# A change to a kernel

A Trainium2 kernel in raw Bass. Each change is traced through the code before it is run; then its result is given, and at the end why.

## The inputs

From the reference program:

~~~python
kernel_name = 'mk_prb_d1_jaxref_r8_80b134'
~~~

The reference program's inputs, by name, type and shape:

~~~text
L0_attn_x: float32 [4, 1024, 128]
L0_attn_wq: float32 [128, 128]
L0_attn_bq: float32 [128]
L0_attn_wk: float32 [128, 128]
L0_attn_bk: float32 [128]
L0_attn_wv: float32 [128, 128]
L0_attn_bv: float32 [128]
L0_attn_wo: float32 [128, 128]
L0_attn_bo: float32 [128]
L0_ffn_norm_scale: float32 [128]
L0_ffn_gate_w: float32 [32, 128]
L0_ffn_gate_b: float32 [32]
L0_ffn_w1: float32 [32, 256, 128]
L0_ffn_b1: float32 [32, 256]
L0_ffn_w2: float32 [32, 128, 128]
L0_ffn_b2: float32 [32, 128]
~~~

## The kernel

This version passes the check below. Parts that the changes do not touch are left out, as marked.

~~~python
from contextlib import ExitStack
import concourse.bass as bass
from concourse import mybir
F32 = mybir.dt.float32
BF16 = mybir.dt.bfloat16
I32 = mybir.dt.int32
U32 = mybir.dt.uint32
ALU = mybir.AluOpType
ACT = mybir.ActivationFunctionType
AX = mybir.AxisListType
P = 128
D = 128
BATCHES = 4
SEQ = 1024
TOKENS = BATCHES * SEQ
TILES = TOKENS // P
BT = SEQ // P
E = 32
K = 4
CAP = TOKENS + P
SLOT_TILES = 160
ROW = D + 2
DEST, WEIGHT = D, D + 1
# ... lines 24 to 29 stand in the diff
UNSEEN = -1.0e30
LIMIT, ALPHA = 7.0, 1.702
EPS = 1e-5
# ... lines 33 to 40 stand in the diff
PT_AT = [0, 2, 4, 6, 8, 9, 10, 11, 12]
def layer(nc, x, wqkv, bq, bk, bv, wo, bo, norm_scale, gate_wT, gate_b, experts, b2, out):
    slots = nc.dram_tensor("slots", [DUMMY + P, ROW], F32).ap()
    parts = nc.dram_tensor("parts", [TOKENS * K, D], F32).ap()
    plan_dram = nc.dram_tensor("plan", [2 * P, 2], I32).ap()
    ctx = ExitStack()
    with ctx:
        def sb(name, shape, dt=F32):
            return ctx.enter_context(nc.sbuf_tensor(name, shape, dt))
        def sem(name):
            return ctx.enter_context(nc.semaphore(name))
        xs = sb("xs", [P, TILES, D])
        wqkv_s = sb("wqkv_s", [P, 3, D])
        wo_s = sb("wo_s", [P, D])
        wvo_s = sb("wvo_s", [P, D])
        bias_s = sb("bias_s", [P, 4])
# ... lines 57 to 59 left out
        gate_raw = sb("gate_raw", [P, E])
        gate_s = sb("gate_s", [P, E])
        b2_s = sb("b2_s", [E + 1, D])
        ident = sb("ident", [P, P])
        earlier = sb("earlier", [P, P], BF16)
        ones_bf = sb("ones_bf", [P, P], BF16)
        ones2 = sb("ones2", [P, 2])
        iota_e = sb("iota_e", [P, E])
        iota_i = sb("iota_i", [P, E], I32)
        ident_bf = sb("ident_bf", [P, P], BF16)
        unseen = sb("unseen", [P, 2 * P], BF16)
        cap_mask = sb("cap_mask", [P, P])
        extra = sb("extra", [P, 1])
        id_i = sb("id_i", [P, SPREAD], I32)
        ids = sb("ids", [P, SPREAD])
        tile_no_i = sb("tile_no_i", [P, 2], I32)
        tile_no = sb("tile_no", [P, 2])
        pad_rows = sb("pad_rows", [P, ROW])
        bnst = sb("bnst", [P, BT, 6])
# ... lines 79 to 87 stand in the diff
        rs_b = sb("rs_b", [P, BT])
        xnT = sb("xnT", [P, SEQ])
        qT = sb("qT", [P, SEQ])
        kT = sb("kT", [P, SEQ])
        v = sb("v", [P, BT, D])
        lg = sb("lg", [P, BT, E])
        mx = sb("mx", [P, BT, 8])
        mi = sb("mi", [P, BT, 8], U32)
        dlt = sb("dlt", [P, BT, K])
        ex = sb("ex", [P, BT, K])
        esum = sb("esum", [P, BT])
        erec = sb("erec", [P, BT])
        wk = sb("wk", [P, BT, K])
        idxf = sb("idxf", [P, BT, K])
        elg = sb("elg", [P, BT, E])
# ... lines 103 to 120 left out
        nt_i = sb("nt_i", [P, E], I32)
        nt_s = sb("nt_s", [P, E], I32)
# ... lines 123 to 131 left out
        plan = sb("plan_s", [P, 2, 2], I32)
        plan_row = sb("plan_row", [1, 4 * P], I32)
        pad_at = sb("pad_at", [P, E], I32)
        wx = sb("wx", [P, U, WCOLS])
        xg = sb("xg", [P, U, ROW])
# ... lines 137 to 148 left out
        big = ctx.enter_context(nc.psum_tensor("big", [P, 2, 1024], F32))
        mid = ctx.enter_context(nc.psum_tensor("mid", [P, 2, 512], F32))
        o_ps_t = ctx.enter_context(nc.psum_tensor("o_ps_t", [P, 512], F32))
# ... lines 152 to 154 left out
        x_loaded = [sem(f"x_loaded{b}") for b in range(BATCHES)]
        const_loaded = sem("const_loaded")
        pool_const = sem("pool_const")
# ... lines 158 to 174 left out
        tile_in = [sem(f"tile_in{u}") for u in range(U)]
        xg_ps, xg_done, h_ps, g_done = sem("xg_ps"), sem("xg_done"), sem("h_ps"), sem("g_done")
        b1p_done, l_done, sl_done, hw_done = sem("b1p_done"), sem("l_done"), sem("sl_done"), sem("hw_done")
        y_ps, y_done = sem("y_ps"), sem("y_done")
# ... lines 179 to 186 left out
        def upto(eng, s, n):
            if not isinstance(n, int) or n > 0:
                eng.wait_ge(s, n + 1)
        def bcast(ap, shape):
            return ap.broadcast_to(shape)
        @block.sync
        def _(sp):
            x_v = x.rearrange("(i p) d -> p i d", p=P)
            sp.dma_start(xs[:, 0:BT, :], x_v[:, 0:BT, :]).then_inc(x_loaded[0], 16)
            sp.dma_start(wqkv_s[:], wqkv).then_inc(const_loaded, 16)
            sp.dma_start(bias_s[:, 0:1], bq).then_inc(const_loaded, 16)
            sp.dma_start(bias_s[:, 1:2], bk).then_inc(const_loaded, 16)
            sp.dma_start(bias_s[:, 2:3], norm_scale).then_inc(const_loaded, 16)
            sp.dma_start(gate_raw[:], gate_wT).then_inc(const_loaded, 16)
            sp.dma_start(gate_b_b[:], gate_b.partition_broadcast(P)).then_inc(const_loaded, 16)
            sp.dma_start(bias_s[:, 3:4], bv).then_inc(const_loaded, 16)
# ... lines 203 to 208 stand in the diff
                for g in range(2):
                    sp.wait_ge(scattered[g], 16 * HALF * (c + 1))
                    sp.sem_inc(pay_free, 1)
            sp.wait_ge(planned, PLAN)
            sp.dma_start(plan_dram.rearrange("(q p) c -> p q c", p=P), plan[:]).then_inc(plan_out, 16)
            sp.wait_ge(pool_const, PAD_READY)
            sp.dma_start(slots[DUMMY:DUMMY + P, :], pad_rows[:]).then_inc(padded, 16)
            sp.wait_ge(plan_out, 16)
            sp.dma_start(plan_row[:], plan_dram.rearrange("(a n) c -> a (n c)", a=1)).then_inc(plan_back, 16)
            pad_reg = [sp.alloc_register(f"pad_reg{n}") for n in range(PADS)]
            with sp.Fori(0, E // PADS) as t:
                sp.reg_load(pad_reg, pad_at[0:1, bass.ds(t * PADS, PADS)])
                for r in pad_reg:
                    sp.dma_start(slots[bass.ds(sp.snap(r, min_val=0, max_val=DUMMY - P), P), :], pad_rows[:])\
# ... lines 223 to 244 stand in the diff
            out_v = out.rearrange("(i p) d -> p i d", p=P)
            n_chunks = TILES // CH
            for q in range(n_chunks + LB - 1):
                if q < n_chunks:
                    if q >= LB:
                        sp.wait_ge(summed, 3 * (q - LB) + 1)
                    sp.dma_start(yl[:, q % LB].rearrange("p i k d -> p i (k d)"),
                                 parts_v[:, q * CH:(q + 1) * CH, :]).then_inc(sum_in[q % LB], 16)
                k = q - LB + 1
                if k >= 0:
                    sp.wait_ge(summed, 3 * k + 3)
                    sp.dma_start(out_v[:, k * CH:(k + 1) * CH, :], xs[:, k * CH:(k + 1) * CH, :]).then_inc(stored, 16)
            sp.wait_ge(stored, 16 * n_chunks)
        @block.gpsimd
        def _(pool):
            made = [0]
            def const(ins, then=True):
                made[0] += 1
                ins.then_inc(pool_const, 1)
                if then:
                    pool.wait_ge(pool_const, made[0])
            const(pool.memset(ident[:], 0.0))
            const(pool.affine_select(out=ident[:], in_=ident[:], compare_op=ALU.not_equal, fill=1.0, base=0,
                                     pattern=[[-1, P]], channel_multiplier=1), False)
            const(pool.memset(ident_bf[:], 0.0))
            const(pool.affine_select(out=ident_bf[:], in_=ident_bf[:], compare_op=ALU.not_equal, fill=1.0, base=0,
                                     pattern=[[-1, P]], channel_multiplier=1), False)
            const(pool.memset(ones_bf[:], 1.0))
            const(pool.affine_select(out=earlier[:], in_=ones_bf[:], compare_op=ALU.is_gt, fill=0.0, base=0,
                                     pattern=[[1, P]], channel_multiplier=-1), False)
            const(pool.iota(iota_i[:], [[1, E]], base=0, channel_multiplier=0), False)
            const(pool.iota(id_i[:], [[K * P, BT], [1, K]], base=0, channel_multiplier=K), False)
            const(pool.iota(tile_no_i[:], [[P, 2]], base=0, channel_multiplier=1), False)
            const(pool.memset(cap_mask[:], 3.0e38))
            const(pool.affine_select(out=cap_mask[:], in_=cap_mask[:], compare_op=ALU.is_ge, fill=MASKED, base=-2,
                                     pattern=[[1, P]], channel_multiplier=-1), False)
            const(pool.memset(unseen[:], 0.0))
            const(pool.affine_select(out=unseen[:], in_=unseen[:], compare_op=ALU.is_ge, fill=UNSEEN, base=-2,
                                     pattern=[[1, 2 * P]], channel_multiplier=-1), False)
            const(pool.memset(vs_pad[:], 0.0), False)
            const(pool.memset(bv_last[:], 0.0), False)
            const(pool.memset(extra[:], float(SEQ - P)))
            const(pool.affine_select(out=extra[:], in_=extra[:], compare_op=ALU.is_ge, fill=0.0, base=-(P - 2),
                                     pattern=[[0, 1]], channel_multiplier=1), False)
            const(pool.memset(pad_rows[:], 0.0), False)
            const(pool.memset(one_row[:], 1.0))
            const(pool.iota(pad_rows[:, DEST:DEST + 1].bitcast(I32), [[0, 1]], base=NOWHERE, channel_multiplier=0))
            assert made[0] == PAD_READY
            slot_limit = pool.to_reg(DUMMY - 1)
            part_limit = pool.to_reg(TOKENS * K - 1)
            with pool.Fori(0, BATCHES) as c:
                for g in range(2):
                    upto(pool, pay_done, BT * c + 4 * g + 4)
                    pool.sem_inc(pool_go, 1)
                    upto(pool, route, ROUTE * c + POS_AT[g])
                    pool.sem_inc(pool_go, 1)
                    for n in range(HALF * g, HALF * g + HALF):
                        pool.indirect_dma_start(slots, bass.IndirectOffsetOnAxis(pos[:, n:n + 1], 0),
                                                pay[:, n, :], None, bounds_check=slot_limit, oob_is_err=False)\
                            .then_inc(scattered[g], 16)
            with pool.Fori(0, SLOT_TILES // U) as it:
                for u in range(U):
                    upto(pool, y_done, it * U + u + 1)
                    pool.sem_inc(pool_go, 1)
                    pool.indirect_dma_start(parts, bass.IndirectOffsetOnAxis(xg[:, u, DEST:DEST + 1].bitcast(U32), 0),
# ... lines 310 to 312 left out
        def _(pe):
            pe.wait_ge(const_loaded, 16 * NCONST)
            pe.wait_ge(pool_const, PAD_READY)
            pe.wait_ge(dve_const, DVE_CONST)
            head_start(pe, xnT_ps, lg_ps, qk_ps, v_ps, rank_ps, s_ps, pt_ps, o_ps, vs_ps, ct_ps, b2_ps, xg_ps, h_ps, y_ps)
            def rows_T(r):
                upto(pe, pt_done, 12 * r - 10)
                for g in range(2):
                    upto(pe, xn_done, BT * r + 4 * (g + 1))
                    for j in range(4):
                        last = pe.transpose(mid[:, g, P * j:P * j + P], xn[:, 4 * g + j, :], ident[:])
                    last.then_inc(xnT_ps, 1)
            def logits(r):
                upto(pe, xnT_done, 2 * r + 2)
                upto(pe, route, ROUTE * r - ROUTE + RANKS_READ)
                for j in range(BT):
                    last = pe.matmul(lg_ps_v[:, j, :], xnT[:, P * j:P * j + P], gate_s[:], start=True, stop=True)
                last.then_inc(lg_ps, 1)
            def ranks(r):
                upto(pe, route, ROUTE * r + MEMBER)
                pe.matmul(rank_ps_v, ones_bf[:], bcast(seen[:].unsqueeze(1), [P, BT, E]), start=True, stop=False)
                for j in range(BT - 1):
                    pe.matmul(rank_ps_v[:, j + 1:BT, :], ones_bf[:],
                              bcast(member[:, j, :].unsqueeze(1), [P, BT - 1 - j, E]), start=False, stop=False)
                pe.matmul(rank_ps_v, earlier[:], member[:], start=False, stop=True).then_inc(rank_ps, 1)
            def comb_T(c):
                upto(pe, route, ROUTE * c + COMB)
                for g in range(2):
                    upto(pe, p_done, BT * c + 3 + g)
                    for j in range(4):
                        last = pe.transpose(big[:, g, 512 + P * j:512 + P * j + P], comb[:, 4 * g + j, :], ident[:])
                    last.then_inc(ct_ps, 1)
            def expert_bias(c):
                for g in range(2):
                    upto(pe, ct_done, 2 * c + g + 1)
                    for j in range(4):
                        last = pe.matmul(big[:, g, 512 + P * j:512 + P * j + P],
                                         combT[:, P * (4 * g + j):P * (4 * g + j + 1)], b2_s[:], start=True, stop=True)
                    last.then_inc(b2_ps, 1)
            def project_qk(r, g):
                for w in range(2):
                    if g == 0:
                        upto(pe, b2_added, 2 * r - 1 + w)
                    else:
                        upto(pe, qk_done, 4 * r + 1 + w)
                    pe.matmul(big[:, w, 512:1024], wqkv_s[:, w, :], xnT[:, 512 * g:512 * g + 512],
                              start=True, stop=True).then_inc(qk_ps, 1)
            def project_v(r):
                for g in range(2):
                    upto(pe, pt_done, 12 * r - 12 + (PT_AT[4], 12)[g])
                    for j in range(4):
                        last = pe.matmul(mid[:, 1 - g, P * j:P * j + P],
                                         xnT[:, P * (4 * g + j):P * (4 * g + j + 1)], wvo_s[:],
                                         start=True, stop=True)
                    last.then_inc(v_ps, 1)
            def scores(c, i):
# ... lines 369 to 374 left out
                for a in range(0, w, 512):
                    n = min(512, w - a)
                    last = pe.matmul(big[:, i % 2, a:a + n], qT[:, P * i:P * i + P],
                                     kT[:, P * i + a:P * i + a + n], start=True, stop=(a > 0 or i == BT - 1))
                if i < BT - 1:
                    last = pe.matmul(big[:, i % 2, 0:2 * P], ident_bf[:], unseen[:], start=False, stop=True)
                last.then_inc(s_ps, 1)
            def transpose_probs(c, i, r):
# ... lines 383 to 387 left out
                if i == 1 and r is not None:
                    upto(pe, xnT_done, 2 * r + 2)
                nb = BT - i
                for m in range((nb + 3) // 4):
                    for j in range(4 * m, min(nb, 4 * m + 4)):
                        last = pe.transpose(mid[:, m, P * (j % 4):P * (j % 4) + P],
                                            prob[:, i % 2, P * j:P * j + P], ident[:])
                    last.then_inc(pt_ps, 1)
            def sum_values(c):
                upto(pe, acc_done, BT * c)
                for j in range(BT - 1):
                    last = pe.matmul(o_ps_t[:, 0:2], v[:, j, :], ones2[:], start=(j == 0), stop=(j == BT - 2))
                last.then_inc(vs_ps, 1)
            def values(c, i):
# ... lines 402 to 407 left out
                for j in range(nb):
                    last = pe.matmul(o_ps_t[:, 0:D], probT[:, i % 2, P * j:P * j + P], v[:, i + j, :],
                                     start=(j == 0), stop=(j == nb - 1 and i < BT - 1))
                if i == BT - 1:
                    last = pe.matmul(o_ps_t[:, 0:D], vs_pad[:], ident[:], start=False, stop=True)
                last.then_inc(o_ps, 1)
            def attend(c, r):
                for i in range(BT):
                    transpose_probs(c, i, r)
                    if i == 0 and r is None:
                        upto(pe, route, ROUTE * BATCHES)
# ... lines 419 to 427 left out
                    if r is not None:
                        if i == 0:
                            rows_T(r)
                        if i == 1:
                            logits(r)
                        if i == RANK_STEP:
                            ranks(r)
                        if i in (6, 7):
                            project_qk(r, i - 6)
                    if i >= 1:
                        values(c, i - 1)
                values(c, BT - 1)
                if r is not None:
                    project_v(r)
                    scores(r, 0)
                    scores(r, 1)
            pe.matmul(o_ps_t[:, 0:D], wqkv_s[:, 2, :], wo_s[:], start=True, stop=True)
# ... lines 445 to 455 stand in the diff
                attend(c, c + 1)
            attend(BATCHES - 1, None)
            def tile_T(it, u):
                n = it * U + u
                pe.wait_ge(tile_in[u], 32 * it + 32)
                upto(pe, xg_done, n - 1 if u >= 1 else it * U)
                pe.transpose(big[:, u % 2, 0:P], xg[:, u, 0:D], ident[:]).then_inc(xg_ps, 1)
            def tile_H(it, u):
                n = it * U + u
                upto(pe, xg_done, n + 1)
                upto(pe, l_done, n - 1 if u >= 1 else it * U)
                pe.matmul(big[:, u % 2, 512:512 + P], wx[:, u, 0:D], xgT[:, u % 2, :], start=True, stop=True)
                pe.matmul(big[:, u % 2, 512 + P:512 + 2 * P], wx[:, u, D:2 * D], xgT[:, u % 2, :],
                          start=True, stop=True).then_inc(h_ps, 1)
            def tile_Y(it, u):
                n = it * U + u
                upto(pe, hw_done, n + 1)
                upto(pe, y_done, n - 1 if u >= 1 else it * U)
                pe.matmul(mid[:, u % 2, 0:D], hw[:, u % 2, :], wx[:, u, 2 * D:3 * D],
# ... lines 475 to 495 stand in the diff
            act.wait_ge(dve_const, DVE_CONST)
            head_start(act, v_done, vs_done, xnT_done, rs_done, tt_done, qk_done, ex_done, pay_done, p_done, pt_done, ct_done, xg_done, sl_done, y_done)
            def rows_T(r):
                for g in range(2):
                    upto(act, xnT_ps, 2 * r + g + 1)
                    act.copy(xnT[:, 512 * g:512 * g + 512], mid[:, g, :]).then_inc(xnT_done, 1)
            def row_scales(r):
                act.copy(rs_b[:], stat[:, 2, bass.ds(r * BT, BT)]).then_inc(rs_done, 1)
            def rms_rows(r):
                upto(act, rs_done, r + 1)
                upto(act, pay_done, BT * r)
                for j in range(BT):
                    act.activation(tt[:, j, :], xn[:, j, :], ACT.Copy, scale=rs_b[:, j:j + 1]).then_inc(tt_done, 1)
            def payload(r, g, free):
                if free is not None:
# ... lines 511 to 515 left out
            def top_exp(r):
                upto(act, route, ROUTE * r + DLT)
# ... lines 518 to 524 left out
            def qk(c, g, w):
                upto(act, qk_ps, 4 * c + 2 * g + w + 1)
                act.activation((qT, kT)[w][:, 512 * g:512 * g + 512], big[:, w, 512:1024], ACT.Identity,
                               bias=(bq_scaled[:, 0:1], bias_s[:, 1:2])[w], scale=(SCALE, 1.0)[w]).then_inc(qk_done, 1)
# ... lines 529 to 549 left out
            def attend(c, r):
                for i in range(BT):
                    if i + 1 < BT:
                        exps(c, i + 1)
                    if i == 3 and r is not None:
# ... lines 555 to 560 left out
                    if r is not None:
# ... lines 562 to 571 left out
                if r is not None:
                    v_in(r)
                    exps(r, 0)
                    payload(r, 1, 2 * c + 2)
            rows_T(0)
            row_scales(0)
            rms_rows(0)
            for g in range(2):
                for w in range(2):
                    qk(0, g, w)
            v_in(0)
            top_exp(0)
            payload(0, 0, None)
            payload(0, 1, None)
            exps(0, 0)
            with act.Fori(0, BATCHES - 1) as c:
                attend(c, c + 1)
            attend(BATCHES - 1, None)
            def tile_X(it, u):
                n = it * U + u
                upto(act, xg_ps, n + 1)
                upto(act, h_ps, n - 1 if u >= 1 else it * U)
                act.activation(xgT[:, u % 2, :], big[:, u % 2, 0:P], ACT.Copy, scale=bias_s[:, 2:3]).then_inc(xg_done, 1)
            def tile_S(it, u):
                n = it * U + u
                upto(act, g_done, n + 1)
                upto(act, hw_done, n - 1 if u >= 1 else it * U)
                act.activation(sl[:, u % 2, :], hg[:, u % 2, :], ACT.Silu, scale=ALPHA).then_inc(sl_done, 1)
            def tile_E(it, u):
                n = it * U + u
# ... lines 602 to 632 stand in the diff
            dve.wait_ge(dve_const, n_const[0])
            const(dve.memset(comb[:, :, E:E + 1], 1.0))
            n_stat = [0]
            def stat_step(ins, wait=True):
                n_stat[0] += 1
# ... lines 638 to 653 stand in the diff
                    for j in range(BT):
                        stat_step(dve.bn_stats(bnst[:, j, :], xs[:, b * BT + j, :]), j == BT - 1)
                    for j in range(BT):
# ... lines 657 to 671 stand in the diff
                upto(dve, route, ROUTE * r + k)
            def normalise(r):
                dve.tensor_copy(st_b[:], stat[:, :, bass.ds(r * BT, BT)]).then_inc(st_done, 1)
                upto(dve, st_done, r + 1)
                upto(dve, tt_done, BT * r)
                for j in range(BT):
                    dve.tensor_scalar(xn[:, j, :], xs[:, bass.ds(r * BT + j, 1), :].rearrange("p a d -> p (a d)"),
                                      st_b[:, 0, j:j + 1], st_b[:, 1, j:j + 1], ALU.subtract, ALU.mult)\
                       .then_inc(xn_done, 1)
            def start_output(r):
                upto(dve, xn_done, BT * r + BT)
                rows = xs[:, bass.ds(r * BT, BT), :]
                dve.tensor_tensor(rows, rows, xn[:], ALU.add).then_inc(base_done, 1)
            def gate(r):
                upto(dve, lg_ps, r + 1)
                dve.tensor_tensor(lg[:], lg_ps_v, bcast(st_b[:, 2, :].unsqueeze(2), [P, BT, E]), ALU.mult)\
                   .then_inc(lg_done, 1)
                upto(dve, lg_done, 2 * r + 1)
                dve.tensor_tensor(lg[:], lg[:], bcast(gate_b_b[:].unsqueeze(1), [P, BT, E]), ALU.add)\
                   .then_inc(lg_done, 1)
            def top(r):
# ... lines 693 to 696 left out
            def top_index(r):
# ... lines 698 to 707 left out
            def one_hot(r):
                own(r, 3)
                dve.tensor_tensor(onehot[:], bcast(iota_e[:].unsqueeze(1), [P, SPREAD, E]),
                                  bcast(idxf[:].rearrange("p j k -> p (j k)").unsqueeze(2), [P, SPREAD, E]),
                                  ALU.is_equal).then_inc(route, 1)
            def members(r):
                own(r, 4)
                hot = onehot[:].rearrange("p (j k) e -> p j k e", k=K)
                dve.tensor_tensor(pairs[:], hot[:, :, 0:2, :], hot[:, :, 2:4, :], ALU.add).then_inc(route, 1)
                own(r, 5)
                dve.tensor_tensor(member[:], pairs[:, :, 0, :], pairs[:, :, 1, :], ALU.add).then_inc(route, 1)
            def members_sum(r):
                own(r, 6)
                dve.tensor_reduce(seen_add[:], member[:].rearrange("p j e -> p e j"), AX.X, ALU.add)\
                   .then_inc(route, 1)
            def slot_ranks(r):
                own(r, 7)
                upto(dve, rank_ps, r + 1)
                dve.tensor_tensor(cw[:].rearrange("p (j k) e -> p j k e", k=K),
                                  onehot[:].rearrange("p (j k) e -> p j k e", k=K),
                                  bcast(rank_ps_v.unsqueeze(2), [P, BT, K, E]), ALU.mult).then_inc(route, 1)
                dve.tensor_tensor(seen[:], seen[:], seen_add[:], ALU.add).then_inc(route, 1)
                own(r, 8)
                dve.tensor_reduce(rank[:], cw[:], AX.X, ALU.add).then_inc(route, 1)
            def weights(r):
                upto(dve, ex_done, 2 * r + 2)
                dve.tensor_reduce(esum[:], ex[:], AX.X, ALU.add).then_inc(route, 1)
                own(r, 11)
                dve.reciprocal(erec[:], esum[:]).then_inc(route, 1)
                own(r, 12)
                dve.tensor_tensor(wk[:], ex[:], bcast(erec[:].unsqueeze(2), [P, BT, K]), ALU.mult)\
                   .then_inc(route, 1)
# ... lines 740 to 749 stand in the diff
                                  wk[:].rearrange("p j k -> p (j k)")[:, n].unsqueeze(2), 1.0 / ALPHA, None, ALU.mult)\
# ... lines 751 to 757 stand in the diff
            def add_bias(c, g):
                upto(dve, b2_ps, 2 * c + g + 1)
                if g == 0:
                    upto(dve, acc_done, BT * c + 4)
                rows = xs[:, bass.ds(c * BT + 4 * g, 4), :]
                dve.tensor_tensor(rows, rows, big[:, g, 512:1024].rearrange("p (j d) -> p j d", d=D), ALU.add)\
                   .then_inc(b2_added, 1)
            def row_max(c, i):
                w = SEQ - P * i
                upto(dve, s_ps, BT * c + i + 1)
                if i == BT - 1:
                    dve.tensor_tensor(big[:, i % 2, 0:P], big[:, i % 2, 0:P], cap_mask[:], ALU.min)\
                       .then_inc(masked, 1)
                    upto(dve, masked, c + 1)
                dve.tensor_reduce(neg_m[:, i:i + 1], big[:, i % 2, 0:w], AX.X, ALU.max, negate=True).then_inc(smax, 1)
            def add_attention(c, k):
                if k == 0:
                    upto(dve, base_done, c + 1)
                if k >= 4:
                    upto(dve, b2_added, 2 * c + 2)
                upto(dve, o_ps, BT * c + k + 1)
                if k == BT - 1:
                    dve.tensor_tensor(rsum[:, k:k + 1], rsum[:, k:k + 1], extra[:], ALU.add).then_inc(den_done, 1)
                    upto(dve, den_done, (BT + 1) * c + BT)
                dve.reciprocal(rden[:, k:k + 1], rsum[:, k:k + 1]).then_inc(den_done, 1)
                upto(dve, den_done, (BT + 1) * c + k + (2 if k == BT - 1 else 1))
                row = xs[:, bass.ds(c * BT + k, 1), :].rearrange("p a d -> p (a d)")
                dve.scalar_tensor_tensor(row, o_ps_t[:, 0:D], rden[:, k:k + 1], row, ALU.mult, ALU.add)\
                   .then_inc(acc_done, 1)
# ... lines 787 to 793 stand in the diff
                    if i == 0:
                        for step in between.get(i, []):
                            step(r)
                    if i + 2 < BT:
                        row_max(c, i + 2)
                    if i > 0:
                        for step in between.get(i, []):
                            step(r)
                    if i == 5:
                        add_bias(c, 0)
                        add_bias(c, 1)
                    if i >= 1:
                        add_attention(c, i - 1)
                    if i == 7 and r is not None:
                        address(r, 0, 2 * c + 1)
                add_attention(c, BT - 1)
                if r is not None:
# ... lines 811 to 816 stand in the diff
                ins.then_inc(planned, 1)
                dve.wait_ge(planned, n_plan[0])
            def make_plan():
                dve.wait_ge(cnt_ps, 1)
                plan_step(dve.tensor_copy(cnt[:], rt_ps_t[:, 0:E]))
                plan_step(dve.tensor_scalar(nt_i[:], cnt[:], float(P - 1), None, ALU.add))
                plan_step(dve.tensor_scalar(nt_s[:], nt_i[:], 7, None, ALU.logical_shift_right))
                plan_step(dve.tensor_copy(nt[:], nt_s[:]))
                plan_step(dve.tensor_tensor_scan(ct[:], one_row[:], nt[:], 0.0, ALU.mult, ALU.add))
                plan_step(dve.tensor_tensor(ge[:], bcast(ct[:].unsqueeze(1), [P, 2, E]),
                                            bcast(tile_no[:].unsqueeze(2), [P, 2, E]), ALU.is_le))
                plan_step(dve.tensor_reduce(eidx[:], ge[:], AX.X, ALU.add))
                plan_step(dve.tensor_tensor(gt[:], ge[:], bcast(nt[:].unsqueeze(1), [P, 2, E]), ALU.mult))
                plan_step(dve.tensor_reduce(excl[:], gt[:], AX.X, ALU.add))
                plan_step(dve.tensor_tensor(loc[:], tile_no[:], excl[:], ALU.subtract))
                plan_step(dve.tensor_scalar(row_f[:], eidx[:], float(CAP), None, ALU.mult))
                plan_step(dve.scalar_tensor_tensor(loc[:], loc[:], float(P), row_f[:], ALU.mult, ALU.add))
                plan_step(dve.tensor_scalar(plan[:, :, 0], eidx[:], float(E - 1), None, ALU.min))
                plan_step(dve.tensor_scalar(plan[:, :, 1], loc[:], float(DUMMY), None, ALU.min))
# ... lines 836 to 861 stand in the diff
            attend(BATCHES - 1, None)
            def tile_HW(it, u):
                n = it * U + u
                upto(dve, sl_done, n + 1)
                upto(dve, l_done, n + 1)
                upto(dve, y_ps, n - 1 if u >= 1 else it * U)
                dve.scalar_tensor_tensor(hw[:, u % 2, :], hl[:, u % 2, :], 1.0 - LIMIT, sl[:, u % 2, :],
                                         ALU.max, ALU.mult).then_inc(hw_done, 1)
            def tile_G(it, u):
                n = it * U + u
                upto(dve, h_ps, n + 1)
                dve.tensor_scalar(b1p[:, u:u + 1], wx[:, u, 3 * D + 1:3 * D + 2], 1.0, None, ALU.add)\
                   .then_inc(b1p_done, 1)
                upto(dve, sl_done, n - 1 if u >= 1 else it * U)
# ... lines 876 to 894 stand in the diff
                dve.tensor_tensor(ya[:, q % 2], y[:, :, 0:2, :], y[:, :, 2:4, :], ALU.add).then_inc(summed, 1)
                dve.wait_ge(summed, 3 * q + 1)
                dve.tensor_tensor(yb[:, q % 2], ya[:, q % 2, :, 0, :], ya[:, q % 2, :, 1, :], ALU.add).then_inc(summed, 1)
                dve.wait_ge(summed, 3 * q + 2)
                rows = xs[:, q * CH:(q + 1) * CH, :]
                dve.tensor_tensor(rows, rows, yb[:, q % 2], ALU.add).then_inc(summed, 1)
                dve.wait_ge(summed, 3 * q + 3)
PAD_READY = 20
DVE_CONST = 10
def kernel(**inputs):
    import numpy as np
    import concourse.bacc as bacc
    from concourse.bass_utils import run_bass_kernel_spmd
    a = {n.replace("L0_attn_", "").replace("L0_ffn_", "f_"): np.asarray(v) for n, v in inputs.items()}
    w1 = a["f_w1"].reshape(E, D, 2, D)
    b1 = a["f_b1"].reshape(E, D, 2)
    experts = np.concatenate([w1[:, :, 0].transpose(0, 2, 1), w1[:, :, 1].transpose(0, 2, 1),
                              a["f_w2"].transpose(0, 2, 1), b1], axis=2)
    arrays = {
# ... lines 914 to 917 left out
        "gate_wT": a["f_gate_w"].T, "gate_b": a["f_gate_b"], "experts": experts, "b2": a["f_b2"],
# ... lines 919 to 925 left out
    return r.results[0]["out"].reshape(BATCHES, SEQ, D)
~~~

## The check

Each version is built for the chip and then run in the instruction-level simulator with its race detector on. The run must end, and the outputs must be finite and agree with the reference within bounds. A version can fail by a data race, a semaphore race, a deadlock, NaN or inf, wrong values, a read of memory that it has not written, or a refusal by the build. The simulator fills memory that was never written with NaN and refuses most reads of bytes that still belong to an earlier tile.

## Change 1, to the kernel above

~~~diff
--- before.py
+++ after.py
@@ -24,6 +24,7 @@
 NOWHERE = 1 << 20
 DUMMY = E * CAP
 WCOLS = 3 * D + 2
+AHEAD = 7
 U = 16
 SCALE = float(D) ** -0.5
 MASKED = -1.0e9
@@ -33,8 +34,8 @@
 SPREAD = K * BT
 HALF = SPREAD // 2
 ROUTE = 23
-DLT, MEMBER, RANKS_READ, COMB = 2, 6, 8, 15
-POS_AT = [19, 23]
+DLT, MEMBER, RANKS_READ, COMB = 2, 6, 8, 23
+POS_AT = [17, 21]
 RANK_STEP = 5
 PADS = 8
 PLAN = 15
@@ -79,9 +80,9 @@
         mv = sb("mv", [P, TILES, 2])
         stat = sb("stat", [P, 3, TILES])
         nv = sb("nv", [P, 2, TILES])
-        nh = sb("nh", [P, TILES])
-        nu = sb("nu", [P, TILES])
-        nbits = sb("nbits", [P, TILES], I32)
+        nh = sb("nh", [P, 2, TILES])
+        nu = sb("nu", [P, 2, TILES])
+        nbits = sb("nbits", [P, 2, TILES], I32)
         st_b = sb("st_b", [P, 3, BT])
         xn = sb("xn", [P, BT, D])
         tt = sb("tt", [P, BT, D])
@@ -203,6 +204,7 @@
             sp.dma_start(wo_s[:], wo).then_inc(const_loaded, 16)
             sp.dma_start(b2_s[0:E, :], b2).then_inc(const_loaded, 16)
             sp.dma_start(b2_s[E:E + 1, :], bo).then_inc(const_loaded, 16)
+            sp.wait_ge(x_loaded[0], 16)
             for b in range(1, BATCHES):
                 sp.dma_start(xs[:, b * BT:(b + 1) * BT, :], x_v[:, b * BT:(b + 1) * BT, :]).then_inc(x_loaded[b], 16)
             for c in range(BATCHES - 1):
@@ -223,22 +225,26 @@
                       .then_inc(padded, 16)
             sp.wait_ge(plan_back, 16)
             sp.wait_ge(padded, 16 * (E + 1))
+            plan_reg = [sp.alloc_register(f"plan_reg{n}") for n in range(2 * U)]
+            def load_weights(u):
+                sp.dma_start(wx[:, u, :], experts[bass.ds(sp.snap(plan_reg[2 * u], min_val=0, max_val=E - 1), 1), :, :]
+                             .rearrange("a p n -> (a p) n")).then_inc(tile_in[u], 16)
+            def load_rows(u):
+                sp.dma_start(xg[:, u, :], slots[bass.ds(sp.snap(plan_reg[2 * u + 1], min_val=0, max_val=DUMMY), P), :])\
+                  .then_inc(tile_in[u], 16)
+            sp.reg_load(plan_reg, plan_row[0:1, 0:2 * U])
+            for u in range(U):
+                load_weights(u)
             for g in range(2):
                 sp.wait_ge(scattered[g], 16 * HALF * BATCHES)
-            plan_reg = [sp.alloc_register(f"plan_reg{n}") for n in range(2 * U)]
-            def load_turn(it, first):
+            for u in range(U):
+                load_rows(u)
+            with sp.Fori(1, SLOT_TILES // U) as it:
                 sp.reg_load(plan_reg, plan_row[0:1, bass.ds(it * (2 * U), 2 * U)])
                 for u in range(U):
-                    if not first:
-                        sp.wait_ge(returned[u], 16 * it)
-                    e = sp.snap(plan_reg[2 * u], min_val=0, max_val=E - 1)
-                    at = sp.snap(plan_reg[2 * u + 1], min_val=0, max_val=DUMMY)
-                    sp.dma_start(xg[:, u, :], slots[bass.ds(at, P), :]).then_inc(tile_in[u], 16)
-                    sp.dma_start(wx[:, u, :], experts[bass.ds(e, 1), :, :].rearrange("a p n -> (a p) n"))\
-                      .then_inc(tile_in[u], 16)
-            load_turn(0, True)
-            with sp.Fori(1, SLOT_TILES // U) as it:
-                load_turn(it, False)
+                    sp.wait_ge(returned[u], 16 * it)
+                    load_rows(u)
+                    load_weights(u)
             for u in range(U):
                 sp.wait_ge(returned[u], 16 * (SLOT_TILES // U))
             parts_v = parts.rearrange("(i p k) d -> p i (k d)", p=P, k=K)
@@ -445,11 +451,11 @@
             pe.matmul(o_ps_t[0:E + 1, D:2 * D], bv_last[:], wo_s[:], start=True, stop=True).then_inc(w_ps, 1)
             rows_T(0)
             logits(0)
-            for g in range(2):
-                project_qk(0, g)
+            project_qk(0, 0)
+            ranks(0)
+            project_qk(0, 1)
             pe.wait_ge(w_done, 2)
             project_v(0)
-            ranks(0)
             scores(0, 0)
             scores(0, 1)
             with pe.Fori(0, BATCHES - 1) as c:
@@ -475,21 +481,18 @@
                           start=True, stop=True).then_inc(y_ps, 1)
             upto(pe, p_done, BT * BATCHES)
             upto(pe, pt_done, 12 * BATCHES)
-            turns = SLOT_TILES // U
-            for u in range(3):
-                tile_T(0, u)
-                if u >= 1:
-                    tile_H(0, u - 1)
-            def turn(it, last):
+            def step(it, u):
+                for stage, ahead in ((tile_T, 7), (tile_H, 5), (tile_Y, 1)):
+                    n = it * U + u + ahead if isinstance(it, int) else None
+                    if n is None or 0 <= n < SLOT_TILES:
+                        stage(it + (u + ahead) // U, (u + ahead) % U)
+            for u in range(-AHEAD, 0):
+                step(0, u)
+            with pe.Fori(0, SLOT_TILES // U - 1) as it:
                 for u in range(U):
-                    if not (last and u + 3 >= U):
-                        tile_T(it + (u + 3) // U, (u + 3) % U)
-                    if not (last and u + 2 >= U):
-                        tile_H(it + (u + 2) // U, (u + 2) % U)
-                    tile_Y(it, u)
-            with pe.Fori(0, turns - 1) as it:
-                turn(it, False)
-            turn(turns - 1, True)
+                    step(it, u)
+            for u in range(U):
+                step(SLOT_TILES // U - 1, u)
         @block.scalar
         def _(act):
             act.wait_ge(const_loaded, 16 * NCONST)
@@ -602,31 +605,24 @@
                 upto(act, y_ps, n + 1)
                 act.activation(ye[:, u, :], mid[:, u % 2, 0:D], ACT.Copy, scale=xg[:, u, WEIGHT:WEIGHT + 1])\
                    .then_inc(y_done, 1)
-            turns = SLOT_TILES // U
-            for u in range(3):
-                tile_X(0, u)
-                if u >= 1:
-                    tile_S(0, u - 1)
-            def turn(it, last):
+            def step(it, u):
+                for stage, ahead in ((tile_X, 6), (tile_S, 3), (tile_E, 0)):
+                    n = it * U + u + ahead if isinstance(it, int) else None
+                    if n is None or 0 <= n < SLOT_TILES:
+                        stage(it + (u + ahead) // U, (u + ahead) % U)
+            for u in range(-AHEAD, 0):
+                step(0, u)
+            with act.Fori(0, SLOT_TILES // U - 1) as it:
                 for u in range(U):
-                    if not (last and u + 3 >= U):
-                        tile_X(it + (u + 3) // U, (u + 3) % U)
-                    if not (last and u + 2 >= U):
-                        tile_S(it + (u + 2) // U, (u + 2) % U)
-                    tile_E(it, u)
-            with act.Fori(0, turns - 1) as it:
-                turn(it, False)
-            turn(turns - 1, True)
+                    step(it, u)
+            for u in range(U):
+                step(SLOT_TILES // U - 1, u)
         @block.vector
         def _(dve):
             n_const = [0]
             def const(ins):
                 n_const[0] += 1
                 ins.then_inc(dve_const, 1)
-            dve.wait_ge(pool_const, PAD_READY)
-            const(dve.tensor_copy(iota_e[:], iota_i[:]))
-            const(dve.tensor_copy(ids[:], id_i[:]))
-            const(dve.tensor_copy(tile_no[:], tile_no_i[:]))
             const(dve.memset(ones2[:], 1.0))
             const(dve.memset(seen[:], 0.0))
             const(dve.memset(comb[:], 0.0))
@@ -638,16 +634,6 @@
                 ins.then_inc(stats, 1)
                 if wait:
                     dve.wait_ge(stats, n_stat[0])
-            def inv_sqrt(dst, a, cols):
-                bits, half, t = nbits[:, cols], nh[:, cols], nv[:, 0, cols]
-                stat_step(dve.tensor_scalar(bits, a.bitcast(I32), -0.5, float(0x5F3759DF), ALU.mult, ALU.add), False)
-                stat_step(dve.tensor_scalar(half, a, -0.5, None, ALU.mult))
-                guess = bits.bitcast(F32)
-                for step in range(3):
-                    stat_step(dve.tensor_tensor(t, guess, guess, ALU.mult))
-                    stat_step(dve.tensor_tensor(t, t, half, ALU.mult))
-                    stat_step(dve.scalar_tensor_tensor(dst, t, 1.5, guess, ALU.add, ALU.mult))
-                    guess = dst
             def moments(b0, b1):
                 for b in range(b0, b1):
                     dve.wait_ge(x_loaded[b], 16)
@@ -657,15 +643,21 @@
                         stat_step(dve.bn_aggr(mv[:, b * BT + j, :], bnst[:, j, :]), j == BT - 1)
             def scales(b0, b1):
                 cols = slice(b0 * BT, b1 * BT)
-                a, var = nu[:, cols], mv[:, cols, 1]
+                var, a, a_rms = mv[:, cols, 1], nu[:, 0, cols], nu[:, 1, cols]
                 stat_step(dve.tensor_copy(stat[:, 0, cols], mv[:, cols, 0]), False)
                 stat_step(dve.tensor_scalar(a, var, EPS, None, ALU.add))
-                inv_sqrt(stat[:, 1, cols], a, cols)
-                t = nv[:, 1, cols]
-                stat_step(dve.tensor_tensor(t, stat[:, 1, cols], stat[:, 1, cols], ALU.mult))
-                stat_step(dve.tensor_tensor(t, t, var, ALU.mult))
-                stat_step(dve.tensor_scalar(a, t, EPS, None, ALU.add))
-                inv_sqrt(stat[:, 2, cols], a, cols)
+                stat_step(dve.reciprocal(nh[:, 0, cols], a), False)
+                stat_step(dve.scalar_tensor_tensor(a_rms, a, EPS, var, ALU.mult, ALU.add))
+                stat_step(dve.tensor_tensor(a_rms, a_rms, nh[:, 0, cols], ALU.mult))
+                a2, bits, half, t, dst = nu[:, :, cols], nbits[:, :, cols], nh[:, :, cols], nv[:, :, cols], stat[:, 1:3, cols]
+                stat_step(dve.tensor_scalar(bits, a2.bitcast(I32), -0.5, float(0x5F3759DF), ALU.mult, ALU.add), False)
+                stat_step(dve.tensor_scalar(half, a2, -0.5, None, ALU.mult))
+                guess = bits.bitcast(F32)
+                for _ in range(3):
+                    stat_step(dve.tensor_tensor(t, guess, guess, ALU.mult))
+                    stat_step(dve.tensor_tensor(t, t, half, ALU.mult))
+                    stat_step(dve.scalar_tensor_tensor(dst, t, 1.5, guess, ALU.add, ALU.mult))
+                    guess = dst
             head_start(dve, xn_done, base_done, st_done, lg_done, top_done, route, masked, smax,
                        den_done, acc_done, b2_added, g_done, b1p_done, l_done, hw_done)
             def own(r, k):
@@ -740,10 +732,11 @@
             def combine(r):
                 dve.tensor_tensor(elg[:], elg[:], bcast(erec[:].unsqueeze(2), [P, BT, E]), ALU.mult)\
                    .then_inc(route, 1)
-                own(r, 14)
+                own(r, 22)
                 dve.tensor_tensor(comb[:, :, 0:E], elg[:], member[:], ALU.mult).then_inc(route, 1)
             def address(r, g, free):
                 n = slice(HALF * g, HALF * g + HALF)
+                own(r, 13)
                 if free is not None:
                     dve.wait_ge(pay_free, free)
                 dve.tensor_scalar(pay[:, n, WEIGHT:WEIGHT + 1],
@@ -751,7 +744,7 @@
                    .then_inc(route, 1)
                 dve.tensor_copy(pay[:, n, DEST:DEST + 1].bitcast(I32), ids[:, n].unsqueeze(2))\
                    .then_inc(route, 1)
-                own(r, 17 + 4 * g)
+                own(r, 15 + 4 * g)
                 dve.tensor_scalar(ids[:, n], ids[:, n], float(K * SEQ), None, ALU.add).then_inc(route, 1)
                 dve.scalar_tensor_tensor(pos[:, n], idxf[:].rearrange("p j k -> p (j k)")[:, n], float(CAP),
                                          rank[:, n], ALU.mult, ALU.add).then_inc(route, 1)
@@ -787,7 +780,7 @@
             def attend(c, r):
                 between = {
                     0: [normalise], 1: [gate, top], 2: [top_index, one_hot], 3: [members, members_sum],
-                    4: [start_output], 6: [slot_ranks, weights], 7: [combine]} if r is not None else {}
+                    4: [start_output], 6: [slot_ranks, weights]} if r is not None else {}
                 if r is None:
                     make_plan()
                 for i in range(BT):
@@ -811,6 +804,7 @@
                     row_max(r, 0)
                     row_max(r, 1)
                     address(r, 1, 2 * c + 2)
+                    combine(r)
             n_plan = [0]
             def plan_step(ins):
                 n_plan[0] += 1
@@ -836,26 +830,32 @@
                 plan_step(dve.scalar_tensor_tensor(pad_at[:], iota_e[:], float(CAP), cnt[:], ALU.mult, ALU.add))
                 assert n_plan[0] == PLAN
             moments(0, 1)
+            dve.wait_ge(pool_const, PAD_READY)
+            const(dve.tensor_copy(iota_e[:], iota_i[:]))
+            const(dve.tensor_copy(ids[:], id_i[:]))
+            const(dve.tensor_copy(tile_no[:], tile_no_i[:]))
             scales(0, 1)
             normalise(0)
             dve.wait_ge(const_loaded, 16 * NCONST)
+            const(dve.tensor_scalar(gate_s[:], gate_raw[:], bias_s[:, 2:3], None, ALU.mult))
             const(dve.tensor_scalar(bq_scaled[:], bias_s[:, 0:1], SCALE, None, ALU.mult))
-            const(dve.tensor_scalar(gate_s[:], gate_raw[:], bias_s[:, 2:3], None, ALU.mult))
             const(dve.tensor_copy(bv_last[:, E:E + 1], bias_s[:, 3:4]))
             assert n_const[0] == DVE_CONST
+            moments(1, 2)
+            for step in (gate, top, top_index, one_hot, members, members_sum):
+                step(0)
             dve.wait_ge(w_ps, 1)
             dve.tensor_copy(wvo_s[:], o_ps_t[:, 0:D]).then_inc(w_done, 1)
             dve.tensor_tensor(b2_s[:], b2_s[:], o_ps_t[0:E + 1, D:2 * D], ALU.add).then_inc(w_done, 1)
-            moments(1, BATCHES)
-            for step in (gate, top, top_index, one_hot, members, members_sum):
-                step(0)
-            for step in (slot_ranks, weights, combine):
+            for step in (slot_ranks, weights):
                 step(0)
             address(0, 0, None)
             address(0, 1, None)
+            combine(0)
             row_max(0, 0)
             row_max(0, 1)
             start_output(0)
+            moments(2, BATCHES)
             scales(1, BATCHES)
             with dve.Fori(0, BATCHES - 1) as c:
                 attend(c, c + 1)
@@ -876,19 +876,21 @@
                 dve.tensor_scalar(hg[:, u % 2, :], big[:, u % 2, 512:512 + P], wx[:, u, 3 * D:3 * D + 1], LIMIT,
                                   ALU.add, ALU.min).then_inc(g_done, 1)
                 upto(dve, b1p_done, n + 1)
+                upto(dve, hw_done, n - 1 if u >= 1 else it * U)
                 dve.tensor_scalar(hl[:, u % 2, :], big[:, u % 2, 512 + P:512 + 2 * P], b1p[:, u:u + 1],
                                   1.0 + LIMIT, ALU.add, ALU.min).then_inc(l_done, 1)
-            turns = SLOT_TILES // U
-            for u in range(2):
-                tile_G(0, u)
-            def turn(it, last):
+            def step(it, u):
+                for stage, ahead in ((tile_HW, 2), (tile_G, 4)):
+                    n = it * U + u + ahead if isinstance(it, int) else None
+                    if n is None or 0 <= n < SLOT_TILES:
+                        stage(it + (u + ahead) // U, (u + ahead) % U)
+            for u in range(-AHEAD, 0):
+                step(0, u)
+            with dve.Fori(0, SLOT_TILES // U - 1) as it:
                 for u in range(U):
-                    tile_HW(it, u)
-                    if not (last and u + 2 >= U):
-                        tile_G(it + (u + 2) // U, (u + 2) % U)
-            with dve.Fori(0, turns - 1) as it:
-                turn(it, False)
-            turn(turns - 1, True)
+                    step(it, u)
+            for u in range(U):
+                step(SLOT_TILES // U - 1, u)
             for q in range(TILES // CH):
                 dve.wait_ge(sum_in[q % LB], 16 * (q // LB + 1))
                 y = yl[:, q % LB]
~~~

### Trace

Step 1. Hunks in order, no judgement.
- Constants: `AHEAD = 7`; `COMB` 15 to 23; `POS_AT` to [17, 21].
- `nh`, `nu`, `nbits` gain a dimension of 2.
- SP: `wait_ge(x_loaded[0], 16)` before the other x loads. First-turn weights into `wx` are issued before the `scattered` waits, rows into `xg` after; `tile_in[u]` is shared by both.
- PE: `ranks(0)` moves between the two `project_qk`; tile loop re-pipelined as T +7, H +5, Y +1.
- ACT: X +6, S +3, E +0.
- DVE: three const copies move later; `scales` is rewritten; `combine` goes last, with own numbers 13, 15/19 and 22; `moments` split; wvo/b2 adds moved; tile loop HW +2, G +4; `tile_G` gains a wait on `hw_done`.

Step 2. Do the `route` counts fit? one_hot gives 4, members 5 and 6, members_sum 7, slot_ranks 8, 9, 10, weights 11, 12, 13. `address(r,0)` gives 14 and 15, `own(r, 15)`, then 16 (ids) and 17 (pos). `address(r,1)` gives 18, 19, `own(r, 19)`, 20, 21. `combine` gives 22, `own(r, 22)`, 23. These match `POS_AT = [17, 21]`, `COMB` 23 and `ROUTE` 23. `wk` is number 13, and `own(r, 13)` stands before its read.

Step 3. Can `combine(r)` overwrite `comb` while PE reads it for c? It runs after `add_bias(c, 1)`, whose `upto(dve, b2_ps, 2 * c + g + 1)` follows the transposes of `comb` on PE. `elg` for the next round is written by DVE in `top_index`, behind its `top_done` wait, and then by ACT; the lines are left out, but `top_exp` begins with `upto(act, route, ROUTE * r + DLT)`, beyond the former round's 23 increments. Ordered.

Step 4. Const counts. Memsets of ones2, seen and comb make 3, so `dve.wait_ge(dve_const, n_const[0])` waits for 3, which covers the comb memset before its column E is rewritten. Then column 4, the copies 5 to 7, gate_s, bq_scaled and bv_last 8 to 10, equal to `DVE_CONST`. `iota_e` no longer falls under that wait. Is its read in `one_hot(0)` ordered? `scales(0, 1)` follows the copies and waits on `stats` increments of later DVE instructions; the Trainium skill gives the VectorE queue as strict FIFO, and the engine holds a later completion behind them. No failure is established here.

Step 5. `scales` algebra: `a_rms = (a*EPS + var) * (1/a)` = var/a + EPS, the old value. `nh[:, 0]` takes the reciprocal without a wait, but the next step waits for a count that includes it. `half` overwrites it only after the product has been waited for. `dst = stat[:, 1:3, cols]` has shape [P, 2, n], like t and guess. All operands are fp32 or int32 in SBUF. `scales(1, BATCHES)` comes after both `moments(1, 2)` and `moments(2, BATCHES)`, so `mv` columns 8 to 31 are written.

Step 6. Start order, looking for a cycle. PE: o_ps_t matmuls, rows_T(0), logits(0), project_qk(0,0), then ranks(0) waiting for route 6. DVE: moments(1,2), gate (lg_ps), up to members_sum, none needing ACT's exps or `v_ps`. Then DVE gives `w_done`, PE passes project_v, ACT passes v_in and top_exp, and DVE's `weights` gets `ex_done`. No cycle. ranks(0) cannot meet gate's PSUM read, since route 6 follows gate.

Step 7. SP loads. `tile_in[u]` reaches 32 only when both DMAs of a turn have landed, and PE waits for `32 * it + 32`. From turn 1 on, `wait_ge(returned[u], 16 * it)` precedes both loads of slot u, hence after the last readers of `wx[:, u]` and `xg[:, u]`. First-turn rows still follow `padded` and both `scattered` waits at 16*16*4 = 1024, which four batches produce. Closed.

Step 8. Tile pipeline, first trips. Prologue u = -7..-1: PE issues T0, T1, T2/H0, ..., T6/H4/Y0. ACT from u=-6: X0 up to X5, S0 at -3. DVE from -4: G0, G1, then HW0/G2, HW1/G3. Then loop step s: DVE issues HW(s+2), G(s+4). At s=0: HW2, G4. For G(4), u=4, the new wait is `upto(dve, hw_done, n - 1)` = 3, i.e. hw_done >= 4: head start 1 plus HW0, HW1, HW2 = 4. Met just in time by the HW of the same step.

Step 9. What of u = 0? In the first loop trip at s = 12, `stage(it + (u + ahead) // U, (u + ahead) % U)` gives for G: (12+4)//16 = 1 and 0, so `tile_G(1, 0)`, n = 16. The wait is
`upto(dve, hw_done, n - 1 if u >= 1 else it * U)`
with it*U = 16, so hw_done >= 17. Issued before it on DVE: HW(12+2) = HW(14). That is fifteen HW tiles, 0 to 14, each with one `.then_inc(hw_done, 1)`. With the head start of 1 that `upto`'s `n + 1` implies, the value is 16. HW(15) is issued at s = 13, after G(16), on the same engine. Can anything else raise `hw_done`? The printed increment is only in `tile_HW`; `head_start` is left out, but a value above 1 would contradict `upto`. The wait cannot be met, so DVE stops for ever.

Step 10. Do the other u = 0 waits have this form? T(16) waits for X(15): ACT step 9, PE step 9, other engine, and X(15) needs T(15) and H(13) of step 8. X(16) waits for H(15), PE step 10, which needs X(15), G(13). H(16) waits for G(15), DVE step 11. G(16)'s `sl_done` wait needs S(15) of ACT step 12, which needs G(15) and HW(13). S(16) wants HW(15), at DVE step 13, behind the blocked G(16). Only the new wait closes on its own engine.

Step 11. Is the stop reached by every schedule? It lies in the static DVE order of the first trip, with no dependence on timing or data. PE then blocks on `l_done`, ACT on `g_done`, pool on `y_done` and SP on `returned`. Nothing found earlier in the attention phase fails. The forecast is a deadlock at `tile_G(1, 0)`: the wait on `hw_done` for 17 while only 16 can arrive.

Verdict before the run: it deadlocks (chance of passing: 3 in 100).

### Result

The version deadlocked.

~~~text
DeadlockException: Deadlock detected!
simulate(): machine quiescent with 16 timeline(s) still parked — deadlock:
  Core 0: DVE waits for an instruction of its own.
  The program has branches, so an instruction said to be still to come may never run.
  Core 0: DVE is stuck at I-3346 (TensorScalarPtr, kernel.py:880): hw_done (Sem176) is 16 and must be >= 17. DVE I-3171 (TensorScalarPtr, kernel.py:868) adds 1 on each pass of its loop, and DVE is stuck in that loop at I-3346; 29 more instructions would add to it.
  Core 0: SP is stuck at I-3668 (FusedRegOps, just before kernel.py:233): returned13 (Sem192) is 0 and must be >= 16. PL I-862 (DMACopy, kernel.py:315) would add 16, but comes 1 instruction after I-861, where PL is stuck.
  Core 0: PE is stuck at I-1648 (Matmult, kernel.py:473): l_done (Sem174) is 17 and must be >= 18. DVE I-3180 (TensorScalarPtr, kernel.py:880) adds 1 on each pass of its loop, and DVE is stuck in that loop at I-3346; 27 more instructions would a
~~~

## Trying a fix

Step 9 found it: DVE's `hw_done` is 16 and must be >= 17 at I-3346, tile 16 of `tile_G`. Reusing `hl` needs only HW through n - 2, so `n - 1` suffices at u = 0. The other `it * U` waits can be met by another engine.

~~~diff
--- before.py
+++ after.py
@@ -877,5 +877,5 @@
                                   ALU.add, ALU.min).then_inc(g_done, 1)
                 upto(dve, b1p_done, n + 1)
-                upto(dve, hw_done, n - 1 if u >= 1 else it * U)
+                upto(dve, hw_done, n - 1)
                 dve.tensor_scalar(hl[:, u % 2, :], big[:, u % 2, 512 + P:512 + 2 * P], b1p[:, u:u + 1],
                                   1.0 + LIMIT, ALU.add, ALU.min).then_inc(l_done, 1)
~~~

For tile 16 the wait becomes `hw_done` >= 16, the value reached after HW(14), the last reader of that half of `hl`. Tile 0 is an integer case, which `upto` skips; later u = 0 tiles come as `it + 1`, so the count stays positive. The other first-slot waits trace through without a cycle. A race hidden behind the stop, such as the unwaited `iota_e` copy, remains possible, but the attention phase has already run past it. Chance of passing: 87 in 100.

The patched version passed the check.

The run confirms that no wait in the tile pipeline closes a cycle once this one asks for `n - 1`, and that outputs agree; the patched version was not run on a chip. The patch cures the fault: the wait still covers the last read of `hl`, and no lookahead is given up. The u = 0 wait on `sl_done` in `tile_G` is also one tile stricter than `hg` needs; it can be met, so mending it is optional. The printed reads of `iota_e`, in `one_hot` and `make_plan`, all stand ahead of the tile loop, so its copy is no example of a race hidden behind the stop.

## Why change 1 failed

The rule comes from the code and the message: an engine runs its stream in order and cannot reach the increment behind its own wait. Before the change `tile_G` had no `hw_done` wait: HW(n - 2) stood ahead of G(n) in the same DVE stream, and the `b1p_done` wait counted an instruction issued after it. A chip would hang too, by the same wait; no chip run is shown.

The trace in hindsight. The trace's forecast of a deadlock was right, and by the real cause; step 9 decided it.

Step 11 is false in "ACT on `g_done`". G(16) increments `g_done` before it blocks, so `g_done` is 18, which is what S(16) needs. ACT stops in S(16) on `hw_done`, 16 against 17, as step 10 implies with "behind the blocked G(16)".

The message confirms `l_done` for PE and `returned` for SP. As printed, it shows neither what PL waits for nor where ACT stops; ACT's stop is counted from the code. Reaching turn 1 settles that the start-up order in step 6 does not deadlock. The head start of 1 rested on the left-out `head_start` and is confirmed by the count of 16. Step 3 leaned on left-out lines for the `elg` writer.

The patched version keeps every other line of the change, so its pass bears out, for this check, the orders argued in steps 2 to 7, the `iota_e` copy of step 4 included.

To carry over. When a wait is added to a software-pipelined stage, or a stage's lookahead is changed, evaluate each case of the wait's count, a special case such as u = 0 at the first turn boundary included. Increments that it asks for from its own engine must be issued earlier in that stream; those from another engine must not themselves depend on what stands behind the wait.
